# A change to a kernel

A Trainium2 kernel in Tile. Each change is traced through the code before it is run; then its result is given, and at the end why.

## The inputs

From the reference program:

~~~python
kernel_name = 'mk_decoder_preln_d1_seqx_r4_1a9427'
~~~

The reference program's inputs, by name, type and shape:

~~~text
x: float32 [8, 112, 256]
ctx_1024: float32 [8, 375, 256]
mask_Bx1xSxS2_ik1: int32 [8, 1, 112, 375]
L0_attn_Wq: float32 [256, 256]
L0_attn_bq: float32 [256]
L0_attn_Wk: float32 [256, 256]
L0_attn_bk: float32 [256]
L0_attn_Wv: float32 [256, 256]
L0_attn_bv: float32 [256]
L0_attn_Wo: float32 [256, 256]
L0_attn_bo: float32 [256]
L0_xattn_Wq: float32 [16, 16]
L0_xattn_Wk: float32 [16, 16]
L0_xattn_Wv: float32 [16, 16]
L0_xattn_Wo: float32 [256, 256]
L0_xattn_bo: float32 [256]
L0_ffn_norm_w: float32 [256]
L0_ffn_Wg: float32 [8, 256]
L0_ffn_Wq: float32 [256, 256]
L0_ffn_Wk: float32 [8, 256, 256]
L0_ffn_Wv: float32 [8, 256, 256]
L0_ffn_Wf: float32 [8, 256, 256]
L0_ffn_gnorm_w: float32 [256]
L0_ffn_Wo: float32 [256, 256]
~~~

## The kernel

This version passes the check below.

~~~python
from contextlib import ExitStack
import concourse.bass as bass
import concourse.tile as tile
from concourse import mybir
from concourse.masks import make_identity
from concourse._compat import with_exitstack
F32 = mybir.dt.float32
I32 = mybir.dt.int32
U32 = mybir.dt.uint32
AF = mybir.ActivationFunctionType
ALU = mybir.AluOpType
AX = mybir.AxisListType
B, S, D = 8, 112, 256
S2, T2, NT2 = 375, 125, 3
H, DH = 16, 16
E = 8
FH, FD = 4, 64
P = 128
EPS = 1e-5
HALF = B // 2
@with_exitstack
def decoder_layer(ctx: ExitStack, tc: tile.TileContext, t: dict, out: bass.AP):
    nc = tc.nc
    const = ctx.enter_context(tc.tile_pool(name="const", bufs=1))
    wts = ctx.enter_context(tc.tile_pool(name="wts", bufs=1))
    keep = ctx.enter_context(tc.tile_pool(name="keep", bufs=1))
    at = ctx.enter_context(tc.tile_pool(name="at", bufs=2))
    ff = ctx.enter_context(tc.tile_pool(name="ff", bufs=2))
    ps_a = ctx.enter_context(tc.tile_pool(name="ps_a", bufs=3, space=bass.MemoryType.PSUM))
    ps_o = ctx.enter_context(tc.tile_pool(name="ps_o", bufs=1, space=bass.MemoryType.PSUM))
    ps_f = ctx.enter_context(tc.tile_pool(name="ps_f", bufs=4, space=bass.MemoryType.PSUM))
    nc.scalar.preload_act_table_set("natural_log_exp_and_others")
    xs = [keep.tile([S, D], F32, tag=f"x{b}", name=f"x{b}") for b in range(B)]
    nc.sync.dma_start(xs[0], t["x"][0])
    def w2(name, eng, n=D):
        w = wts.tile([P, 2, n], F32, tag=name, name=name)
        eng.dma_start(w, t[name].rearrange("(c p) n -> p c n", p=P))
        return w
    def cols(name):
        c = const.tile([P, 2], F32, tag=name, name=name)
        nc.gpsimd.dma_start(c, t[name])
        return c
    def rows(name):
        r = const.tile([S, D], F32, tag=name, name=name)
        nc.gpsimd.dma_start(r, t[name].partition_broadcast(S))
        return r
    a_wq = w2("a_wq", nc.sync)
    a_wk = w2("a_wk", nc.sync)
    a_wv = w2("a_wv", nc.sync)
    a_bq, a_bk = cols("a_bq"), cols("a_bk")
    a_bv = rows("a_bv")
    a_wo = w2("a_wo", nc.sync)
    a_bo = rows("a_bo")
    ident = const.tile([P, P], F32, tag="ident", name="ident")
    make_identity(nc, ident)
    one_c = const.tile([P, 1], F32, tag="one_c", name="one_c")
    nc.vector.memset(one_c, 1.0)
    blk8 = const.tile([P, 8], F32, tag="blk8", name="blk8")
    blk2 = const.tile([P, 2], F32, tag="blk2", name="blk2")
    for blk, n in ((blk8, 8), (blk2, 2)):
        w = P // n
        nc.gpsimd.memset(blk, 1.0)
        nc.gpsimd.affine_select(
            out=blk, in_=blk, compare_op=ALU.is_ge, fill=0.0, base=0,
            pattern=[[-w, n]], channel_multiplier=1,
        )
        nc.gpsimd.affine_select(
            out=blk, in_=blk, compare_op=ALU.is_ge, fill=0.0, base=w - 1,
            pattern=[[w, n]], channel_multiplier=-1,
        )
    causal = const.tile([S, S], F32, tag="causal", name="causal")
    nc.gpsimd.memset(causal, 0.0)
    nc.gpsimd.affine_select(
        out=causal, in_=causal, compare_op=ALU.is_ge, fill=-1e30, base=0,
        pattern=[[-1, S]], channel_multiplier=1,
    )
    ntri = const.tile([S, S], F32, tag="ntri", name="ntri")
    csum = const.tile([S, S], F32, tag="csum", name="csum")
    for m, on, off in ((ntri, -1.0, 0.0), (csum, 0.5, -0.5)):
        nc.gpsimd.memset(m, on)
        nc.gpsimd.affine_select(
            out=m, in_=m, compare_op=ALU.is_ge, fill=off, base=0,
            pattern=[[1, S]], channel_multiplier=-1,
        )
    iota8 = const.tile([S, E], F32, tag="iota8", name="iota8")
    for e in range(E):
        nc.vector.memset(iota8[:, e : e + 1], float(e))
    bd = {}
    for name in ("c_wq", "c_wk", "c_wv"):
        m = wts.tile([P, P], F32, tag=name, name=name)
        nc.gpsimd.memset(m, 0.0)
        for h in range(8):
            sl = slice(h * DH, (h + 1) * DH)
            nc.gpsimd.dma_start(m[sl, sl], t[name])
        bd[name] = m
    for b in range(1, B):
        nc.sync.dma_start(xs[b], t["x"][b])
    c_wo = w2("c_wo", nc.sync)
    c_bo = rows("c_bo")
    f_nw, f_gw = cols("f_nw"), cols("f_gw")
    f_wg = w2("f_wg", nc.sync, E)
    f_wq = w2("f_wq", nc.sync)
    f_wo = w2("f_wo", nc.sync)
    f_wk = wts.tile([P, E, 2, D], F32, tag="f_wk", name="f_wk")
    f_wfv = wts.tile([P, E, 2, 2, D], F32, tag="f_wfv", name="f_wfv")
    def load_expert(e):
        nc.sync.dma_start(f_wk[:, e], t["f_wk"][e].rearrange("(c p) n -> p c n", p=P))
        nc.sync.dma_start(f_wfv[:, e, :, 0], t["f_wf"][e].rearrange("(c p) n -> p c n", p=P))
        nc.sync.dma_start(f_wfv[:, e, :, 1], t["f_wv"][e].rearrange("(c p) n -> p c n", p=P))
    c_m = wts.tile([P, P], F32, tag="c_m", name="c_m")
    pm = ps_a.tile([P, 512], F32, tag="pa", name="pm")
    nc.tensor.matmul(pm[:, :P], bd["c_wq"], bd["c_wk"], start=True, stop=True)
    nc.vector.tensor_copy(c_m, pm[:, :P])
    c_vo = wts.tile([P, 2, D], F32, tag="c_vo", name="c_vo")
    for c in range(2):
        pm = ps_a.tile([P, 512], F32, tag="pa", name="pm")
        nc.tensor.matmul(pm[:, :D], bd["c_wv"], c_wo[:, c, :], start=True, stop=True)
        nc.vector.tensor_copy(c_vo[:, c, :], pm[:, :D])
    def rsqrt(pool, v, tag):
        ve = pool.tile([S, 1], F32, tag=f"{tag}ve", name=f"{tag}ve")
        y = pool.tile([S, 1], F32, tag=f"{tag}y", name=f"{tag}y")
        w = pool.tile([S, 1], F32, tag=f"{tag}w", name=f"{tag}w")
        r = pool.tile([S, 1], F32, tag=f"{tag}r", name=f"{tag}r")
        nc.vector.tensor_scalar(ve, v, EPS, None, ALU.add)
        nc.scalar.activation(y, ve, AF.Ln)
        nc.scalar.activation(y, y, AF.Exp, scale=-0.5)
        nc.vector.scalar_tensor_tensor(w, y, y, ve, ALU.mult, ALU.mult)
        nc.vector.tensor_scalar(w, w, -0.5, 1.5, ALU.mult, ALU.add)
        nc.vector.tensor_tensor(r, y, w, ALU.mult)
        return r
    def moments(pool, x, tag):
        st = pool.tile([S, 6], F32, tag=f"{tag}st", name=f"{tag}st")
        mv = pool.tile([S, 2], F32, tag=f"{tag}mv", name=f"{tag}mv")
        nc.vector.bn_stats(st, x)
        nc.vector.bn_aggr(mv, st)
        return mv
    def transposed(pool, psum, ptag, src, tag, scale=None, dst=None):
        pt = psum.tile([P, 512], F32, tag=ptag, name=f"pt_{tag}")
        for c in range(2):
            nc.tensor.transpose(
                pt[:, c * S : (c + 1) * S], src[:, c * P : (c + 1) * P], ident[:S, :S]
            )
        if dst is None:
            dst = pool.tile([P, 2, S], F32, tag=tag, name=tag)
        if scale is None:
            nc.scalar.copy(dst, pt[:, : 2 * S].rearrange("p (c s) -> p c s", c=2))
        else:
            for c in range(2):
                nc.vector.tensor_scalar(
                    dst[:, c, :], pt[:, c * S : (c + 1) * S], scale[:, c : c + 1], None, ALU.mult
                )
        return dst
    def proj(psum_ap, lhs, rhs):
        for c in range(2):
            nc.tensor.matmul(psum_ap, lhs(c), rhs(c), start=(c == 0), stop=(c == 1))
    def softmax_head(ps, maskb, n, scale, nm, sums, h, tag):
        z = at.tile([S, n], F32, tag=f"{tag}z", name=f"{tag}z", bufs=3)
        nc.vector.tensor_tensor_reduce(
            z, ps, maskb, -scale, 3e38, ALU.add, ALU.min, nm[:, h : h + 1]
        )
        e = at.tile([S, n], F32, tag=f"{tag}e", name=f"{tag}e", bufs=3)
        nc.scalar.activation(
            e, z, AF.Exp, bias=nm[:, h : h + 1], scale=-1.0, accum_out=sums[:, h : h + 1]
        )
        return e
    def attn_out(po, sums, w, xin, bias, tag):
        rs = at.tile([S, H], F32, tag="rs", name="rs")
        nc.vector.reciprocal(rs, sums)
        o = at.tile([S, H, DH], F32, tag="o", name="o")
        nc.vector.tensor_tensor(
            o,
            po[:S, :D].rearrange("p (h d) -> p h d", h=H),
            rs.unsqueeze(2).to_broadcast([S, H, DH]),
            ALU.mult,
        )
        oT = transposed(at, ps_a, "pa", o.rearrange("p h d -> p (h d)"), "oT")
        py = ps_a.tile([P, 512], F32, tag="pa", name="py")
        proj(py[:S, :D], lambda c: oT[:, c, :], lambda c: w[:, c, :])
        xb = at.tile([S, D], F32, tag="xb", name="xb")
        nc.gpsimd.tensor_tensor(xb, xin, bias, ALU.add)
        nc.vector.tensor_tensor(xin, py[:S, :D], xb, ALU.add)
    def normed_T(pool, psum, ptag, x, tag):
        mv = moments(pool, x, tag)
        r = rsqrt(pool, mv[:, 1:2], tag)
        u = pool.tile([S, D], F32, tag=f"{tag}u", name=f"{tag}u")
        nc.vector.tensor_scalar(u, x, mv[:, 0:1], r, ALU.subtract, ALU.mult)
        return transposed(pool, psum, ptag, u, f"{tag}T")
    def self_attention(b):
        x = xs[b]
        hT = normed_T(at, ps_a, "pa", x, "ln")
        pq = ps_a.tile([P, 512], F32, tag="pa", name="pq")
        for m in range(2):
            proj(pq[:, m * S : (m + 1) * S], lambda c: a_wq[:, c, m * P : (m + 1) * P], lambda c: hT[:, c, :])
        qT = at.tile([P, 2, S], F32, tag="qT", name="qT")
        for m in range(2):
            nc.vector.tensor_scalar(
                qT[:, m, :], pq[:, m * S : (m + 1) * S], a_bq[:, m : m + 1], None, ALU.add
            )
        pk = ps_a.tile([P, 512], F32, tag="pa", name="pk")
        for m in range(2):
            proj(pk[:, m * S : (m + 1) * S], lambda c: a_wk[:, c, m * P : (m + 1) * P], lambda c: hT[:, c, :])
        kx = at.tile([P, 2, 8, S], F32, tag="kx", name="kx")
        for m in range(2):
            nc.vector.scalar_tensor_tensor(
                kx[:, m],
                pk[:, m * S : (m + 1) * S].unsqueeze(1).to_broadcast([P, 8, S]),
                a_bk[:, m : m + 1],
                blk8.unsqueeze(2).to_broadcast([P, 8, S]),
                ALU.add,
                ALU.mult,
            )
        pv = ps_a.tile([P, 512], F32, tag="pa", name="pv")
        proj(pv[:S, :D], lambda c: hT[:, c, :], lambda c: a_wv[:, c, :])
        v = at.tile([S, D], F32, tag="v", name="v")
        nc.vector.tensor_tensor(v, pv[:S, :D], a_bv, ALU.add)
        nm = at.tile([S, H], F32, tag="nm", name="nm")
        sums = at.tile([S, H], F32, tag="sums", name="sums")
        po = ps_o.tile([P, 512], F32, tag="po", name="po")
        for g in range(4):
            m = g // 2
            psc = ps_a.tile([P, 512], F32, tag="pa", name="psc")
            nc.tensor.matmul(
                psc[:S, : 4 * S],
                qT[:, m, :],
                kx[:, m, (g % 2) * 4 : (g % 2) * 4 + 4, :].rearrange("p h s -> p (h s)"),
                start=True,
                stop=True,
            )
            pe = ps_a.tile([P, 512], F32, tag="pa", name="pe")
            for j in range(4):
                e = softmax_head(
                    psc[:S, j * S : (j + 1) * S], causal, S, 0.25, nm, sums, 4 * g + j, "sa"
                )
                nc.tensor.transpose(pe[:S, j * S : (j + 1) * S], e, ident[:S, :S])
            eT = at.tile([S, 4, S], F32, tag="eT", name="eT")
            nc.vector.tensor_copy(eT, pe[:S, : 4 * S].rearrange("p (h s) -> p h s", h=4))
            for j in range(4):
                hs = slice((4 * g + j) * DH, (4 * g + j + 1) * DH)
                nc.tensor.matmul(po[:S, hs], eT[:, j, :], v[:, hs], start=True, stop=True)
        attn_out(po, sums, a_wo, x, a_bo, "sa")
    def cross_attention(b):
        x = xs[b]
        cx = at.tile([T2, NT2, D], F32, tag="cx", name="cx")
        nc.sync.dma_start(cx, t["ctx"][b].rearrange("(n p) d -> p n d", p=T2))
        mi = at.tile([S, S2], I32, tag="mi", name="mi")
        nc.sync.dma_start(mi, t["mask"][b])
        mb = at.tile([S, S2], F32, tag="mb", name="mb")
        nc.vector.tensor_scalar(mb, mi, 0.0, -1e20, ALU.is_equal, ALU.mult)
        cT = at.tile([P, 2, S2], F32, tag="cT", name="cT")
        for m in range(2):
            pc = ps_a.tile([P, 512], F32, tag="pa", name="pc")
            for n in range(NT2):
                nc.tensor.transpose(
                    pc[:, n * T2 : (n + 1) * T2], cx[:, n, m * P : (m + 1) * P], ident[:T2, :T2]
                )
            nc.scalar.copy(cT[:, m, :], pc[:, :S2])
        hT = normed_T(at, ps_a, "pa", x, "ln")
        pq = ps_a.tile([P, 512], F32, tag="pa", name="pq")
        for m in range(2):
            nc.tensor.matmul(pq[:, m * S : (m + 1) * S], c_m, hT[:, m, :], start=True, stop=True)
        qx = at.tile([P, 2, 8, S], F32, tag="kx", name="qx")
        for m in range(2):
            nc.vector.tensor_tensor(
                qx[:, m],
                pq[:, m * S : (m + 1) * S].unsqueeze(1).to_broadcast([P, 8, S]),
                blk8.unsqueeze(2).to_broadcast([P, 8, S]),
                ALU.mult,
            )
        nm = at.tile([S, H], F32, tag="nm", name="nm")
        sums = at.tile([S, H], F32, tag="sums", name="sums")
        po = ps_o.tile([P, 512], F32, tag="po", name="po")
        for h in range(H):
            m = h // 8
            psc = ps_a.tile([P, 512], F32, tag="pa", name="psc")
            nc.tensor.matmul(psc[:S, :S2], qx[:, m, h % 8, :], cT[:, m, :], start=True, stop=True)
            e = softmax_head(psc[:S, :S2], mb, S2, 1.0 / 16.0, nm, sums, h, "ca")
            pe = ps_a.tile([P, 512], F32, tag="pa", name="pe")
            for n in range(NT2):
                nc.tensor.transpose(
                    pe[:T2, n * S : (n + 1) * S], e[:, n * T2 : (n + 1) * T2], ident[:S, :S]
                )
            eT = at.tile([T2, NT2, S], F32, tag="ceT", name="ceT")
            src = pe[:T2, : NT2 * S].rearrange("p (n s) -> p n s", n=NT2)
            if h % 2:
                nc.scalar.copy(eT, src)
            else:
                nc.vector.tensor_copy(eT, src)
            hs = slice(h * DH, (h + 1) * DH)
            for n in range(NT2):
                nc.tensor.matmul(
                    po[:S, hs], eT[:, n, :], cx[:, n, hs], start=(n == 0), stop=(n == NT2 - 1)
                )
        attn_out(po, sums, c_vo, x, c_bo, "ca")
    def log_sigmoid(src, p, n, tag):
        a = ff.tile([p, n], F32, tag=f"{tag}a", name=f"{tag}a")
        nc.scalar.activation(a, src, AF.Abs)
        nc.scalar.activation(a, a, AF.Exp, scale=-1.0)
        nc.scalar.activation(a, a, AF.Ln, bias=one_c[:p])
        nc.vector.scalar_tensor_tensor(a, src, 0.0, a, ALU.min, ALU.subtract)
        return a
    def route(b, xnT):
        pl = ps_f.tile([P, 512], F32, tag="pf", name="pl")
        proj(pl[:S, :E], lambda c: xnT(c), lambda c: f_wg[:, c, :])
        def small(name, n=E, dt=F32):
            return ff.tile([S, n], dt, tag=name, name=name)
        nmx, sm = small("nmx", 1), small("sm", 1)
        nc.vector.tensor_reduce(nmx, pl[:S, :E], AX.X, ALU.max, negate=True)
        s = small("s")
        nc.scalar.activation(s, pl[:S, :E], AF.Exp, bias=nmx, accum_out=sm)
        nc.vector.reciprocal(sm, sm)
        nc.vector.tensor_scalar(s, s, sm, None, ALU.mult)
        m8, i8, if8 = small("m8"), small("i8", E, U32), small("if8", 2)
        nc.vector.max(m8, s)
        nc.vector.max_index(i8, m8, s)
        nc.vector.tensor_copy(if8, i8[:, 0:2])
        sel = small("sel")
        nc.vector.tensor_scalar(sel, iota8, if8[:, 0:1], None, ALU.is_equal)
        nc.vector.scalar_tensor_tensor(sel, iota8, if8[:, 1:2], sel, ALU.is_equal, ALU.add)
        den = small("den", 1)
        nc.vector.tensor_tensor(den, m8[:, 0:1], m8[:, 1:2], ALU.add)
        nc.vector.reciprocal(den, den)
        rw = keep.tile([S, E], F32, tag=f"rw{b}", name=f"rw{b}")
        nc.vector.scalar_tensor_tensor(rw, s, den, sel, ALU.mult, ALU.mult)
        sel8 = keep.tile([S, E], F32, tag=f"sel8{b}", name=f"sel8{b}")
        nc.vector.tensor_scalar(sel8, sel, 0.125, None, ALU.mult)
        return rw, sel8
    def ffn_half(hf):
        bs = range(hf * HALF, (hf + 1) * HALF)
        N = HALF * S
        xnT = ff.tile([P, 2, N], F32, tag="xnT", name=f"xnT{hf}")
        rws, qxs, accs = {}, {}, {}
        for i, b in enumerate(bs):
            tok = slice(i * S, (i + 1) * S)
            mv = moments(ff, xs[b], "fl")
            r = rsqrt(ff, mv[:, 1:2], "fl")
            ms = ff.tile([S, 1], F32, tag="ms", name="ms")
            nc.vector.scalar_tensor_tensor(ms, r, r, mv[:, 1:2], ALU.mult, ALU.mult)
            r2 = rsqrt(ff, ms, "fm")
            nc.vector.tensor_tensor(r2, r, r2, ALU.mult)
            u = ff.tile([S, D], F32, tag="fu", name="fu")
            nc.vector.tensor_scalar(u, xs[b], mv[:, 0:1], r2, ALU.subtract, ALU.mult)
            transposed(ff, ps_f, "pf", u, "fuT", scale=f_nw, dst=xnT[:, :, tok])
            rws[b] = route(b, lambda c: xnT[:, c, tok])
        def swish_T(w, m, name):
            pk = ps_f.tile([P, 512], F32, tag="pf", name=name)
            proj(pk[:, :N], lambda c: w(c, m), lambda c: xnT[:, c, :])
            sg = log_sigmoid(pk[:, :N], P, N, "k")
            nc.scalar.activation(sg, sg, AF.Exp)
            return pk[:, :N], sg
        qall = ff.tile([P, 2, N], F32, tag="kT", name=f"qall{hf}")
        for m in range(2):
            pk, sg = swish_T(lambda c, m: f_wq[:, c, m * P : (m + 1) * P], m, "pfq")
            nc.vector.tensor_tensor(qall[:, m, :], pk, sg, ALU.mult)
        for i, b in enumerate(bs):
            q = keep.tile([P, 2, 2, S], F32, tag=f"qx{i}", name=f"qx{b}")
            for m in range(2):
                nc.gpsimd.tensor_tensor(
                    q[:, m],
                    qall[:, m, i * S : (i + 1) * S].unsqueeze(1).to_broadcast([P, 2, S]),
                    blk2.unsqueeze(2).to_broadcast([P, 2, S]),
                    ALU.mult,
                )
            qxs[b] = q
            accs[b] = keep.tile([S, D], F32, tag=f"acc{i}", name=f"acc{b}")
        for e in range(E):
            kT = ff.tile([P, 2, N], F32, tag="kT", name=f"kT{hf}_{e}")
            for m in range(2):
                pk, sg = swish_T(lambda c, m: f_wk[:, e, c, m * P : (m + 1) * P], m, "pfk")
                nc.vector.tensor_tensor(kT[:, m, :], pk, sg, ALU.mult)
            for i, b in enumerate(bs):
                tok = slice(i * S, (i + 1) * S)
                slots(
                    b, e, lambda c: xnT[:, c, tok], lambda m: kT[:, m, tok], qxs[b], *rws[b], accs[b]
                )
        for b in bs:
            ffn_out(b, accs[b])
    def slots(b, e, xnT, kT, qx, rw, sel8, acc):
        pfv = ps_f.tile([P, 512], F32, tag="pf", name="pfv")
        proj(pfv[:S, :], lambda c: xnT(c), lambda c: f_wfv[:, e, c].rearrange("p k n -> p (k n)"))
        ls = log_sigmoid(pfv[:S, :D], S, D, "f")
        v = ff.tile([S, D], F32, tag="fv", name="fv")
        nc.scalar.copy(v, pfv[:S, D:])
        cm = ff.tile([S, S], F32, tag="cm", name="cm")
        nc.gpsimd.tensor_scalar(cm, csum, sel8[:, e : e + 1], 1.0, ALU.mult, ALU.mult)
        pg = ps_f.tile([P, 512], F32, tag="pf", name="pg")
        nc.tensor.matmul(pg[:S, :D], cm, ls, start=True, stop=True)
        dec = ff.tile([S, D], F32, tag="dec", name="dec")
        nc.scalar.activation(dec, pg[:S, :D], AF.Exp)
        inv = ff.tile([S, D], F32, tag="inv", name="inv")
        nc.scalar.activation(inv, pg[:S, :D], AF.Exp, scale=-1.0)
        nc.scalar.activation(ls, ls, AF.Exp, scale=sel8[:, e : e + 1])
        sn = ff.tile([S, D], F32, tag="sn", name="sn")
        nc.vector.scalar_tensor_tensor(sn, ls, 1.0, inv, ALU.subtract, ALU.mult)
        sT = transposed(ff, ps_f, "pf", sn, "sT")
        def masked_products(name, lhs, rhs):
            pp = ps_f.tile([P, 512], F32, tag="pf", name=f"p{name}")
            for m in range(2):
                nc.tensor.matmul(
                    pp[:S, m * 2 * S : (m + 1) * 2 * S],
                    lhs(m),
                    rhs[:, m].rearrange("p r s -> p (r s)"),
                    start=True,
                    stop=True,
                )
            r = ff.tile([S, FH, S], F32, tag=name, name=name)
            nc.vector.tensor_tensor(
                r,
                pp[:S, : FH * S].rearrange("p (h s) -> p h s", h=FH),
                ntri.unsqueeze(1).to_broadcast([S, FH, S]),
                ALU.mult,
            )
            return r
        def apply(name, w, vals):
            po = ps_f.tile([P, 512], F32, tag="pf", name=name)
            for h in range(FH):
                hs = slice(h * FD, (h + 1) * FD)
                nc.tensor.matmul(po[:S, hs], w[:, h, :], vals[:, hs], start=True, stop=True)
            return po[:S, :D]
        aT = masked_products("aT", kT, qx)
        pok = apply("pok", aT, sn)
        ok = ff.tile([S, FH, FD], F32, tag="ok", name="ok")
        okf = ok.rearrange("p h m -> p (h m)")
        nc.vector.tensor_tensor(okf, pok, dec, ALU.mult)
        mx = ff.tile([S, FH], F32, tag="mx", name="mx")
        nc.vector.tensor_reduce(mx, ok, AX.X, ALU.max)
        nc.gpsimd.tensor_tensor(ok, ok, mx.unsqueeze(2).to_broadcast([S, FH, FD]), ALU.subtract)
        nc.scalar.activation(okf, okf, AF.Exp)
        fac = ff.tile([S, FH], F32, tag="fac", name="fac")
        nc.vector.tensor_reduce(fac, ok, AX.X, ALU.add)
        nc.vector.reciprocal(fac, fac)
        nc.vector.tensor_scalar(fac, fac, rw[:, e : e + 1], None, ALU.mult)
        qg = ff.tile([S, FH, FD], F32, tag="qg", name="qg")
        qgf = qg.rearrange("p h m -> p (h m)")
        nc.gpsimd.tensor_tensor(qgf, okf, dec, ALU.mult)
        nc.gpsimd.tensor_tensor(qg, qg, fac.unsqueeze(2).to_broadcast([S, FH, FD]), ALU.mult)
        pt = ps_f.tile([P, 512], F32, tag="pf", name="ptq")
        for m in range(2):
            nc.tensor.transpose(pt[:, m * S : (m + 1) * S], qgf[:, m * P : (m + 1) * P], ident[:S, :S])
        qgx = ff.tile([P, 2, 2, S], F32, tag="qgx", name="qgx")
        for m in range(2):
            nc.vector.tensor_tensor(
                qgx[:, m],
                pt[:, m * S : (m + 1) * S].unsqueeze(1).to_broadcast([P, 2, S]),
                blk2.unsqueeze(2).to_broadcast([P, 2, S]),
                ALU.mult,
            )
        tT = masked_products("tT", lambda m: sT[:, m, :], qgx)
        pov = apply("pov", tT, v)
        if e == 0:
            nc.vector.tensor_copy(acc, pov)
        else:
            nc.vector.tensor_tensor(acc, pov, acc, ALU.add)
    def ffn_out(b, acc):
        mv = moments(ff, acc, "go")
        ms = ff.tile([S, 1], F32, tag="ms", name="ms")
        nc.vector.scalar_tensor_tensor(ms, mv[:, 0:1], mv[:, 0:1], mv[:, 1:2], ALU.mult, ALU.add)
        r = rsqrt(ff, ms, "go")
        y = ff.tile([S, D], F32, tag="fu", name="y")
        nc.vector.tensor_scalar(y, acc, r, None, ALU.mult)
        yT = transposed(ff, ps_f, "pf", y, "yT", scale=f_gw)
        py = ps_f.tile([P, 512], F32, tag="pf", name="pfy")
        proj(py[:S, :D], lambda c: yT[:, c, :], lambda c: f_wo[:, c, :])
        o = ff.tile([S, D], F32, tag="fo", name="fo")
        nc.vector.tensor_tensor(o, py[:S, :D], xs[b], ALU.add)
        nc.sync.dma_start(out[b], o)
    for b in range(B):
        self_attention(b)
        cross_attention(b)
        if b < 2:
            for e in range(b * 4, b * 4 + 4):
                load_expert(e)
        if b == HALF:
            ffn_half(0)
    ffn_half(1)
def kernel(**inputs):
    import numpy as np
    import concourse.bacc as bacc
    from concourse.bass_utils import run_bass_kernel_spmd
    i = {k: np.asarray(v) for k, v in inputs.items()}
    column = lambda v: v.reshape(2, P).T
    arrays = {
        "x": i["x"],
        "ctx": i["ctx_1024"],
        "mask": i["mask_Bx1xSxS2_ik1"].reshape(B, S, S2),
        "a_wq": i["L0_attn_Wq"],
        "a_wk": i["L0_attn_Wk"],
        "a_wv": i["L0_attn_Wv"],
        "a_wo": i["L0_attn_Wo"],
        "a_bq": column(i["L0_attn_bq"]),
        "a_bk": column(i["L0_attn_bk"]),
        "a_bv": i["L0_attn_bv"],
        "a_bo": i["L0_attn_bo"],
        "c_wq": i["L0_xattn_Wq"],
        "c_wk": i["L0_xattn_Wk"],
        "c_wv": i["L0_xattn_Wv"],
        "c_wo": i["L0_xattn_Wo"].T,
        "c_bo": i["L0_xattn_bo"],
        "f_nw": column(i["L0_ffn_norm_w"]),
        "f_wg": i["L0_ffn_Wg"].T,
        "f_wq": i["L0_ffn_Wq"].T,
        "f_wk": i["L0_ffn_Wk"].transpose(0, 2, 1),
        "f_wv": i["L0_ffn_Wv"].transpose(0, 2, 1),
        "f_wf": i["L0_ffn_Wf"].transpose(0, 2, 1),
        "f_gw": column(i["L0_ffn_gnorm_w"]),
        "f_wo": i["L0_ffn_Wo"].T,
    }
    arrays = {k: np.ascontiguousarray(v) for k, v in arrays.items()}
    nc = bacc.Bacc("TRN2", target_bir_lowering=False, num_devices=1)
    args = {
        k: nc.dram_tensor(f"in_{k}", v.shape, mybir.dt.from_np(v.dtype), kind="ExternalInput").ap()
        for k, v in arrays.items()
    }
    out = nc.dram_tensor("out_0", (B, S, D), F32, kind="ExternalOutput").ap()
    with tile.TileContext(nc) as tc:
        decoder_layer(tc, args, out)
    r = run_bass_kernel_spmd(nc, [{f"in_{k}": v for k, v in arrays.items()}], core_ids=[0])
    return r.results[0]["out_0"]
~~~

## The check

Each version is built for the chip and then run in the instruction-level simulator with its race detector on. The run must end, and the outputs must be finite and agree with the reference within bounds. A version can fail by a data race, a semaphore race, a deadlock, NaN or inf, wrong values, a read of memory that it has not written, or a refusal by the build. The simulator fills memory that was never written with NaN and refuses most reads of bytes that still belong to an earlier tile. Tile gives a tile its slot at its first write; tiles of one tag take their slots in the order in which the code first writes them, while other ready work may be reordered; a deadlock over slots is found when the kernel is built.

## Change 1, to the kernel above

~~~diff
--- before.py
+++ after.py
@@ -18,6 +18,18 @@
 P = 128
 EPS = 1e-5
 HALF = B // 2
+DEPTH = 3
+def interleaved(gens, depth):
+    gens, live = iter(gens), []
+    while True:
+        while len(live) < depth and (g := next(gens, None)) is not None:
+            live.append(g)
+        if not live:
+            return
+        for g in list(live):
+            if next(g, live) is live:
+                live.remove(g)
+            yield
 @with_exitstack
 def decoder_layer(ctx: ExitStack, tc: tile.TileContext, t: dict, out: bass.AP):
     nc = tc.nc
@@ -26,9 +38,8 @@
     keep = ctx.enter_context(tc.tile_pool(name="keep", bufs=1))
     at = ctx.enter_context(tc.tile_pool(name="at", bufs=2))
     ff = ctx.enter_context(tc.tile_pool(name="ff", bufs=2))
-    ps_a = ctx.enter_context(tc.tile_pool(name="ps_a", bufs=3, space=bass.MemoryType.PSUM))
-    ps_o = ctx.enter_context(tc.tile_pool(name="ps_o", bufs=1, space=bass.MemoryType.PSUM))
-    ps_f = ctx.enter_context(tc.tile_pool(name="ps_f", bufs=4, space=bass.MemoryType.PSUM))
+    ps = ctx.enter_context(tc.tile_pool(name="ps", bufs=6, space=bass.MemoryType.PSUM))
+    ps_o = ctx.enter_context(tc.tile_pool(name="ps_o", bufs=2, space=bass.MemoryType.PSUM))
     nc.scalar.preload_act_table_set("natural_log_exp_and_others")
     xs = [keep.tile([S, D], F32, tag=f"x{b}", name=f"x{b}") for b in range(B)]
     nc.sync.dma_start(xs[0], t["x"][0])
@@ -108,12 +119,12 @@
         nc.sync.dma_start(f_wfv[:, e, :, 0], t["f_wf"][e].rearrange("(c p) n -> p c n", p=P))
         nc.sync.dma_start(f_wfv[:, e, :, 1], t["f_wv"][e].rearrange("(c p) n -> p c n", p=P))
     c_m = wts.tile([P, P], F32, tag="c_m", name="c_m")
-    pm = ps_a.tile([P, 512], F32, tag="pa", name="pm")
+    pm = ps.tile([P, 512], F32, tag="ps", name="pm")
     nc.tensor.matmul(pm[:, :P], bd["c_wq"], bd["c_wk"], start=True, stop=True)
     nc.vector.tensor_copy(c_m, pm[:, :P])
     c_vo = wts.tile([P, 2, D], F32, tag="c_vo", name="c_vo")
     for c in range(2):
-        pm = ps_a.tile([P, 512], F32, tag="pa", name="pm")
+        pm = ps.tile([P, 512], F32, tag="ps", name="pm")
         nc.tensor.matmul(pm[:, :D], bd["c_wv"], c_wo[:, c, :], start=True, stop=True)
         nc.vector.tensor_copy(c_vo[:, c, :], pm[:, :D])
     def rsqrt(pool, v, tag):
@@ -134,8 +145,8 @@
         nc.vector.bn_stats(st, x)
         nc.vector.bn_aggr(mv, st)
         return mv
-    def transposed(pool, psum, ptag, src, tag, scale=None, dst=None):
-        pt = psum.tile([P, 512], F32, tag=ptag, name=f"pt_{tag}")
+    def transposed(pool, src, tag, scale=None, dst=None):
+        pt = ps.tile([P, 512], F32, tag="ps", name=f"pt_{tag}")
         for c in range(2):
             nc.tensor.transpose(
                 pt[:, c * S : (c + 1) * S], src[:, c * P : (c + 1) * P], ident[:S, :S]
@@ -153,12 +164,12 @@
     def proj(psum_ap, lhs, rhs):
         for c in range(2):
             nc.tensor.matmul(psum_ap, lhs(c), rhs(c), start=(c == 0), stop=(c == 1))
-    def softmax_head(ps, maskb, n, scale, nm, sums, h, tag):
-        z = at.tile([S, n], F32, tag=f"{tag}z", name=f"{tag}z", bufs=3)
+    def softmax_head(scores, maskb, n, scale, nm, sums, h, tag, bufs):
+        z = at.tile([S, n], F32, tag=f"{tag}z", name=f"{tag}z", bufs=bufs)
         nc.vector.tensor_tensor_reduce(
-            z, ps, maskb, -scale, 3e38, ALU.add, ALU.min, nm[:, h : h + 1]
+            z, scores, maskb, -scale, 3e38, ALU.add, ALU.min, nm[:, h : h + 1]
         )
-        e = at.tile([S, n], F32, tag=f"{tag}e", name=f"{tag}e", bufs=3)
+        e = at.tile([S, n], F32, tag=f"{tag}e", name=f"{tag}e", bufs=bufs)
         nc.scalar.activation(
             e, z, AF.Exp, bias=nm[:, h : h + 1], scale=-1.0, accum_out=sums[:, h : h + 1]
         )
@@ -173,22 +184,22 @@
             rs.unsqueeze(2).to_broadcast([S, H, DH]),
             ALU.mult,
         )
-        oT = transposed(at, ps_a, "pa", o.rearrange("p h d -> p (h d)"), "oT")
-        py = ps_a.tile([P, 512], F32, tag="pa", name="py")
+        oT = transposed(at, o.rearrange("p h d -> p (h d)"), "oT")
+        py = ps.tile([P, 512], F32, tag="ps", name="py")
         proj(py[:S, :D], lambda c: oT[:, c, :], lambda c: w[:, c, :])
         xb = at.tile([S, D], F32, tag="xb", name="xb")
         nc.gpsimd.tensor_tensor(xb, xin, bias, ALU.add)
         nc.vector.tensor_tensor(xin, py[:S, :D], xb, ALU.add)
-    def normed_T(pool, psum, ptag, x, tag):
+    def normed_T(pool, x, tag):
         mv = moments(pool, x, tag)
         r = rsqrt(pool, mv[:, 1:2], tag)
         u = pool.tile([S, D], F32, tag=f"{tag}u", name=f"{tag}u")
         nc.vector.tensor_scalar(u, x, mv[:, 0:1], r, ALU.subtract, ALU.mult)
-        return transposed(pool, psum, ptag, u, f"{tag}T")
+        return transposed(pool, u, f"{tag}T")
     def self_attention(b):
         x = xs[b]
-        hT = normed_T(at, ps_a, "pa", x, "ln")
-        pq = ps_a.tile([P, 512], F32, tag="pa", name="pq")
+        hT = normed_T(at, x, "ln")
+        pq = ps.tile([P, 512], F32, tag="ps", name="pq")
         for m in range(2):
             proj(pq[:, m * S : (m + 1) * S], lambda c: a_wq[:, c, m * P : (m + 1) * P], lambda c: hT[:, c, :])
         qT = at.tile([P, 2, S], F32, tag="qT", name="qT")
@@ -196,47 +207,57 @@
             nc.vector.tensor_scalar(
                 qT[:, m, :], pq[:, m * S : (m + 1) * S], a_bq[:, m : m + 1], None, ALU.add
             )
-        pk = ps_a.tile([P, 512], F32, tag="pa", name="pk")
+        pk = ps.tile([P, 512], F32, tag="ps", name="pk")
         for m in range(2):
             proj(pk[:, m * S : (m + 1) * S], lambda c: a_wk[:, c, m * P : (m + 1) * P], lambda c: hT[:, c, :])
-        kx = at.tile([P, 2, 8, S], F32, tag="kx", name="kx")
-        for m in range(2):
+        kxs = []
+        for m in range(2):
+            kx = at.tile([P, 8, S], F32, tag="kx", name="kx", bufs=3)
             nc.vector.scalar_tensor_tensor(
-                kx[:, m],
+                kx,
                 pk[:, m * S : (m + 1) * S].unsqueeze(1).to_broadcast([P, 8, S]),
                 a_bk[:, m : m + 1],
                 blk8.unsqueeze(2).to_broadcast([P, 8, S]),
                 ALU.add,
                 ALU.mult,
             )
-        pv = ps_a.tile([P, 512], F32, tag="pa", name="pv")
+            kxs.append(kx)
+        pv = ps.tile([P, 512], F32, tag="ps", name="pv")
         proj(pv[:S, :D], lambda c: hT[:, c, :], lambda c: a_wv[:, c, :])
         v = at.tile([S, D], F32, tag="v", name="v")
         nc.vector.tensor_tensor(v, pv[:S, :D], a_bv, ALU.add)
+        yield
         nm = at.tile([S, H], F32, tag="nm", name="nm")
         sums = at.tile([S, H], F32, tag="sums", name="sums")
         po = ps_o.tile([P, 512], F32, tag="po", name="po")
-        for g in range(4):
+        def group(g):
             m = g // 2
-            psc = ps_a.tile([P, 512], F32, tag="pa", name="psc")
+            psc = ps.tile([P, 512], F32, tag="ps", name="psc")
             nc.tensor.matmul(
                 psc[:S, : 4 * S],
                 qT[:, m, :],
-                kx[:, m, (g % 2) * 4 : (g % 2) * 4 + 4, :].rearrange("p h s -> p (h s)"),
+                kxs[m][:, (g % 2) * 4 : (g % 2) * 4 + 4, :].rearrange("p h s -> p (h s)"),
                 start=True,
                 stop=True,
             )
-            pe = ps_a.tile([P, 512], F32, tag="pa", name="pe")
+            yield
+            es = [
+                softmax_head(
+                    psc[:S, j * S : (j + 1) * S], causal, S, 0.25, nm, sums, 4 * g + j, "sa", 6
+                )
+                for j in range(4)
+            ]
+            yield
+            pe = ps.tile([P, 512], F32, tag="ps", name="pe")
             for j in range(4):
-                e = softmax_head(
-                    psc[:S, j * S : (j + 1) * S], causal, S, 0.25, nm, sums, 4 * g + j, "sa"
-                )
-                nc.tensor.transpose(pe[:S, j * S : (j + 1) * S], e, ident[:S, :S])
+                nc.tensor.transpose(pe[:S, j * S : (j + 1) * S], es[j], ident[:S, :S])
             eT = at.tile([S, 4, S], F32, tag="eT", name="eT")
             nc.vector.tensor_copy(eT, pe[:S, : 4 * S].rearrange("p (h s) -> p h s", h=4))
+            yield
             for j in range(4):
                 hs = slice((4 * g + j) * DH, (4 * g + j + 1) * DH)
                 nc.tensor.matmul(po[:S, hs], eT[:, j, :], v[:, hs], start=True, stop=True)
+        yield from interleaved((group(g) for g in range(4)), 2)
         attn_out(po, sums, a_wo, x, a_bo, "sa")
     def cross_attention(b):
         x = xs[b]
@@ -248,33 +269,38 @@
         nc.vector.tensor_scalar(mb, mi, 0.0, -1e20, ALU.is_equal, ALU.mult)
         cT = at.tile([P, 2, S2], F32, tag="cT", name="cT")
         for m in range(2):
-            pc = ps_a.tile([P, 512], F32, tag="pa", name="pc")
+            pc = ps.tile([P, 512], F32, tag="ps", name="pc")
             for n in range(NT2):
                 nc.tensor.transpose(
                     pc[:, n * T2 : (n + 1) * T2], cx[:, n, m * P : (m + 1) * P], ident[:T2, :T2]
                 )
             nc.scalar.copy(cT[:, m, :], pc[:, :S2])
-        hT = normed_T(at, ps_a, "pa", x, "ln")
-        pq = ps_a.tile([P, 512], F32, tag="pa", name="pq")
+        yield
+        hT = normed_T(at, x, "ln")
+        pq = ps.tile([P, 512], F32, tag="ps", name="pq")
         for m in range(2):
             nc.tensor.matmul(pq[:, m * S : (m + 1) * S], c_m, hT[:, m, :], start=True, stop=True)
-        qx = at.tile([P, 2, 8, S], F32, tag="kx", name="qx")
-        for m in range(2):
+        qxs = []
+        for m in range(2):
+            qx = at.tile([P, 8, S], F32, tag="kx", name="qx", bufs=3)
             nc.vector.tensor_tensor(
-                qx[:, m],
+                qx,
                 pq[:, m * S : (m + 1) * S].unsqueeze(1).to_broadcast([P, 8, S]),
                 blk8.unsqueeze(2).to_broadcast([P, 8, S]),
                 ALU.mult,
             )
+            qxs.append(qx)
+        yield
         nm = at.tile([S, H], F32, tag="nm", name="nm")
         sums = at.tile([S, H], F32, tag="sums", name="sums")
         po = ps_o.tile([P, 512], F32, tag="po", name="po")
-        for h in range(H):
+        def head(h):
             m = h // 8
-            psc = ps_a.tile([P, 512], F32, tag="pa", name="psc")
-            nc.tensor.matmul(psc[:S, :S2], qx[:, m, h % 8, :], cT[:, m, :], start=True, stop=True)
-            e = softmax_head(psc[:S, :S2], mb, S2, 1.0 / 16.0, nm, sums, h, "ca")
-            pe = ps_a.tile([P, 512], F32, tag="pa", name="pe")
+            psc = ps.tile([P, 512], F32, tag="ps", name="psc")
+            nc.tensor.matmul(psc[:S, :S2], qxs[m][:, h % 8, :], cT[:, m, :], start=True, stop=True)
+            e = softmax_head(psc[:S, :S2], mb, S2, 1.0 / 16.0, nm, sums, h, "ca", 3)
+            yield
+            pe = ps.tile([P, 512], F32, tag="ps", name="pe")
             for n in range(NT2):
                 nc.tensor.transpose(
                     pe[:T2, n * S : (n + 1) * S], e[:, n * T2 : (n + 1) * T2], ident[:S, :S]
@@ -285,11 +311,13 @@
                 nc.scalar.copy(eT, src)
             else:
                 nc.vector.tensor_copy(eT, src)
+            yield
             hs = slice(h * DH, (h + 1) * DH)
             for n in range(NT2):
                 nc.tensor.matmul(
                     po[:S, hs], eT[:, n, :], cx[:, n, hs], start=(n == 0), stop=(n == NT2 - 1)
                 )
+        yield from interleaved((head(h) for h in range(H)), 3)
         attn_out(po, sums, c_vo, x, c_bo, "ca")
     def log_sigmoid(src, p, n, tag):
         a = ff.tile([p, n], F32, tag=f"{tag}a", name=f"{tag}a")
@@ -299,7 +327,7 @@
         nc.vector.scalar_tensor_tensor(a, src, 0.0, a, ALU.min, ALU.subtract)
         return a
     def route(b, xnT):
-        pl = ps_f.tile([P, 512], F32, tag="pf", name="pl")
+        pl = ps.tile([P, 512], F32, tag="ps", name="pl")
         proj(pl[:S, :E], lambda c: xnT(c), lambda c: f_wg[:, c, :])
         def small(name, n=E, dt=F32):
             return ff.tile([S, n], dt, tag=name, name=name)
@@ -339,10 +367,11 @@
             nc.vector.tensor_tensor(r2, r, r2, ALU.mult)
             u = ff.tile([S, D], F32, tag="fu", name="fu")
             nc.vector.tensor_scalar(u, xs[b], mv[:, 0:1], r2, ALU.subtract, ALU.mult)
-            transposed(ff, ps_f, "pf", u, "fuT", scale=f_nw, dst=xnT[:, :, tok])
+            transposed(ff, u, "fuT", scale=f_nw, dst=xnT[:, :, tok])
             rws[b] = route(b, lambda c: xnT[:, c, tok])
+            yield
         def swish_T(w, m, name):
-            pk = ps_f.tile([P, 512], F32, tag="pf", name=name)
+            pk = ps.tile([P, 512], F32, tag="ps", name=name)
             proj(pk[:, :N], lambda c: w(c, m), lambda c: xnT[:, c, :])
             sg = log_sigmoid(pk[:, :N], P, N, "k")
             nc.scalar.activation(sg, sg, AF.Exp)
@@ -362,27 +391,36 @@
                 )
             qxs[b] = q
             accs[b] = keep.tile([S, D], F32, tag=f"acc{i}", name=f"acc{b}")
-        for e in range(E):
+        yield
+        def keys(e):
             kT = ff.tile([P, 2, N], F32, tag="kT", name=f"kT{hf}_{e}")
             for m in range(2):
                 pk, sg = swish_T(lambda c, m: f_wk[:, e, c, m * P : (m + 1) * P], m, "pfk")
                 nc.vector.tensor_tensor(kT[:, m, :], pk, sg, ALU.mult)
-            for i, b in enumerate(bs):
-                tok = slice(i * S, (i + 1) * S)
-                slots(
-                    b, e, lambda c: xnT[:, c, tok], lambda m: kT[:, m, tok], qxs[b], *rws[b], accs[b]
-                )
+            return kT
+        def units():
+            kT = keys(0)
+            for e in range(E):
+                cur = kT
+                for i, b in enumerate(bs):
+                    tok = slice(i * S, (i + 1) * S)
+                    yield slots(b, e, xnT[:, :, tok], cur[:, :, tok], qxs[b], *rws[b], accs[b])
+                    if i == 1 and e + 1 < E:
+                        kT = keys(e + 1)
+        yield from interleaved(units(), DEPTH)
         for b in bs:
             ffn_out(b, accs[b])
+            yield
     def slots(b, e, xnT, kT, qx, rw, sel8, acc):
-        pfv = ps_f.tile([P, 512], F32, tag="pf", name="pfv")
-        proj(pfv[:S, :], lambda c: xnT(c), lambda c: f_wfv[:, e, c].rearrange("p k n -> p (k n)"))
+        pfv = ps.tile([P, 512], F32, tag="ps", name="pfv")
+        proj(pfv[:S, :], lambda c: xnT[:, c, :], lambda c: f_wfv[:, e, c].rearrange("p k n -> p (k n)"))
         ls = log_sigmoid(pfv[:S, :D], S, D, "f")
         v = ff.tile([S, D], F32, tag="fv", name="fv")
         nc.scalar.copy(v, pfv[:S, D:])
+        yield
         cm = ff.tile([S, S], F32, tag="cm", name="cm")
         nc.gpsimd.tensor_scalar(cm, csum, sel8[:, e : e + 1], 1.0, ALU.mult, ALU.mult)
-        pg = ps_f.tile([P, 512], F32, tag="pf", name="pg")
+        pg = ps.tile([P, 512], F32, tag="ps", name="pg")
         nc.tensor.matmul(pg[:S, :D], cm, ls, start=True, stop=True)
         dec = ff.tile([S, D], F32, tag="dec", name="dec")
         nc.scalar.activation(dec, pg[:S, :D], AF.Exp)
@@ -391,9 +429,10 @@
         nc.scalar.activation(ls, ls, AF.Exp, scale=sel8[:, e : e + 1])
         sn = ff.tile([S, D], F32, tag="sn", name="sn")
         nc.vector.scalar_tensor_tensor(sn, ls, 1.0, inv, ALU.subtract, ALU.mult)
-        sT = transposed(ff, ps_f, "pf", sn, "sT")
+        yield
+        sT = transposed(ff, sn, "sT")
         def masked_products(name, lhs, rhs):
-            pp = ps_f.tile([P, 512], F32, tag="pf", name=f"p{name}")
+            pp = ps.tile([P, 512], F32, tag="ps", name=f"p{name}")
             for m in range(2):
                 nc.tensor.matmul(
                     pp[:S, m * 2 * S : (m + 1) * 2 * S],
@@ -411,12 +450,13 @@
             )
             return r
         def apply(name, w, vals):
-            po = ps_f.tile([P, 512], F32, tag="pf", name=name)
+            po = ps.tile([P, 512], F32, tag="ps", name=name)
             for h in range(FH):
                 hs = slice(h * FD, (h + 1) * FD)
                 nc.tensor.matmul(po[:S, hs], w[:, h, :], vals[:, hs], start=True, stop=True)
             return po[:S, :D]
-        aT = masked_products("aT", kT, qx)
+        aT = masked_products("aT", lambda m: kT[:, m, :], qx)
+        yield
         pok = apply("pok", aT, sn)
         ok = ff.tile([S, FH, FD], F32, tag="ok", name="ok")
         okf = ok.rearrange("p h m -> p (h m)")
@@ -433,7 +473,8 @@
         qgf = qg.rearrange("p h m -> p (h m)")
         nc.gpsimd.tensor_tensor(qgf, okf, dec, ALU.mult)
         nc.gpsimd.tensor_tensor(qg, qg, fac.unsqueeze(2).to_broadcast([S, FH, FD]), ALU.mult)
-        pt = ps_f.tile([P, 512], F32, tag="pf", name="ptq")
+        yield
+        pt = ps.tile([P, 512], F32, tag="ps", name="ptq")
         for m in range(2):
             nc.tensor.transpose(pt[:, m * S : (m + 1) * S], qgf[:, m * P : (m + 1) * P], ident[:S, :S])
         qgx = ff.tile([P, 2, 2, S], F32, tag="qgx", name="qgx")
@@ -444,7 +485,9 @@
                 blk2.unsqueeze(2).to_broadcast([P, 2, S]),
                 ALU.mult,
             )
+        yield
         tT = masked_products("tT", lambda m: sT[:, m, :], qgx)
+        yield
         pov = apply("pov", tT, v)
         if e == 0:
             nc.vector.tensor_copy(acc, pov)
@@ -457,21 +500,25 @@
         r = rsqrt(ff, ms, "go")
         y = ff.tile([S, D], F32, tag="fu", name="y")
         nc.vector.tensor_scalar(y, acc, r, None, ALU.mult)
-        yT = transposed(ff, ps_f, "pf", y, "yT", scale=f_gw)
-        py = ps_f.tile([P, 512], F32, tag="pf", name="pfy")
+        yT = transposed(ff, y, "yT", scale=f_gw)
+        py = ps.tile([P, 512], F32, tag="ps", name="pfy")
         proj(py[:S, :D], lambda c: yT[:, c, :], lambda c: f_wo[:, c, :])
         o = ff.tile([S, D], F32, tag="fo", name="fo")
         nc.vector.tensor_tensor(o, py[:S, :D], xs[b], ALU.add)
         nc.sync.dma_start(out[b], o)
-    for b in range(B):
-        self_attention(b)
-        cross_attention(b)
+    def attention(b):
+        yield from self_attention(b)
+        yield from cross_attention(b)
         if b < 2:
             for e in range(b * 4, b * 4 + 4):
                 load_expert(e)
-        if b == HALF:
-            ffn_half(0)
-    ffn_half(1)
+    def run(gen):
+        for _ in gen:
+            pass
+    run(interleaved((attention(b) for b in range(HALF)), 2))
+    second = interleaved((attention(b) for b in range(HALF, B)), 1)
+    run(interleaved([second, ffn_half(0)], 2))
+    run(ffn_half(1))
 def kernel(**inputs):
     import numpy as np
     import concourse.bacc as bacc
~~~

### Trace

1. The diff, hunk by hunk.
- `DEPTH = 3` and `interleaved`: a round-robin over Python generators, which sets the order in which instructions are traced.
- Pools: `ps_a` (3), `ps_o` (1) and `ps_f` (4) become `ps` (6, tag `ps`) and `ps_o` (2, tag `po`).
- `pm`, `transposed`, `normed_T`, `attn_out`: moved to tag `ps`.
- `softmax_head`: `z` and `e` take `bufs`, 6 for `sa` and 3 for `ca`.
- `self_attention`: `kx` is split into two `[P, 8, S]` tiles, tag `kx`, `bufs=3`; groups become generators at depth 2.
- `cross_attention`: `qx` is split likewise; heads run at depth 3.
- `ffn_half`: `keys`, `units`; `slots` units run at depth `DEPTH`.
- `slots`: six `yield`s; `xnT` and `kT` become sliced operands; pool `ff` keeps `bufs=2`.
- Driver: batches 0 to 3 at depth 2, then batches 4 to 7 at depth 1 beside `ffn_half(0)`, then `ffn_half(1)`.

2. `interleaved`. `next(g, live) is live` is true only on exhaustion, since a bare `yield` gives None. `live` is refilled only at the head of a round, and `list(live)` is a copy, so removal is safe. With depth 3, three generators are fetched before any of them runs. A generator of `slots` does no work until its first `next`.

3. PSUM space. A `[P, 512]` fp32 tile is 2048 bytes, one bank. 6 + 2 = 8 banks, and the Trainium skill's PSUM page gives 8 per partition. It fits exactly. SBUF: `kx` goes from 2 × 7168 = 14336 to 3 × 3584 = 10752 bytes; `saz` and `sae` go from 3 to 6 slots of 448 bytes each, at most +2688. The net is a reduction, so space closes.

4. `kx` with two batches. Order of first writes: A0, A1, B0, B1, then the `qx` tiles. With 3 slots B1 waits for A0, read last by A's groups 0 and 1. Does a `ps` tile of A's groups wait behind one of B that needs B1? After `kx` B writes only `pv`, which does not read `kx`; the first `psc` reading B1 is B's group 2, traced after A's group 1. `qxB1` waits for `qxA0`, last read by A's head 7; B's head 8 comes later. This closes.

5. `sae` with 6 slots. Trace order of the `e` tiles is A0×4, B0×4, A1×4, B1×4, then `pe` of A0. The third tile of B0 waits for A0's transposes. The `ps` tiles traced before `pe` A0 are four `psc`, needing no `e`; four held plus one is 5 of 6. `pe` A0 reads only A0's tiles, which have slots. It can run, and frees them for the rest. Closed.

6. `cae` with 3 slots, six heads in flight: A0, B0, A1, B1, A2, B2, each writing `psc`, `z`, `e` before `pe` A0. `e` of B1 waits for `pe` A0. Six `psc` fill `ps`; is one free for `pe` A0? `z` of A0 is read by the Exp into `e` A0, then free, so the three later `z` tiles get slots and their `psc` tiles are released by `tensor_tensor_reduce`. `pe` A0 finds a slot. Closed.

7. `po`: at most two tiles are open, with 2 slots. Each is started and finished per column slice; cross heads use disjoint columns `hs`. Could three open accumulations in one bank damage each other? The three matmuls over `n` of one head are traced together between yields, so within `po` the group of a head finishes before the next head's begins; the Trainium skill states that MATMULs start and complete in program order. Interleaving by the scheduler of ready matmuls touching the same tile would be held by the tracked write order. No fault is found.

8. `kT`: the order is `qall`, `kT0`, `kT1`, ... in 2 slots. For the first fetch, unit 0 and unit 1 are yielded, and resuming for unit 2 runs `keys(1)`. That needs `qall` released, read only by the gpsimd multiplies. `keys(2)` is traced when unit 6 is fetched, after units 3 to 5 ended, so unit 3's read of `kT0` precedes. `cur` is bound before the slice. Closed. Expert weights 0 to 7 are loaded in batches 0 and 1, before `ffn_half(0)`.

9. `slots`, the first three units A, B, C (e = 0, b = 0, 1, 2). They advance in lockstep:
- round 1: `pfv`, `ls`, `v` for A, B, C;
- round 2: `cm`, `pg`, `dec`, `inv`, `sn` for A, B, C;
- round 3: `sT`, `aT` for A, B, C;
- round 4: `pok` and on for A, B, C.
Batches 4 to 7 add `ps` tiles between these but do not alter this relative order.

10. The tag `fa` (`ls`) has 2 slots. `ls` of C waits for A's last read, `scalar_tensor_tensor(sn, ls, ...)` in round 2. `pg` of A precedes `pg` of C in tag `ps`, and needs only A's `ls` and `cm`. It proceeds, so `ls` is not circular. `fv`: `v` of C waits for A's `pov`; it holds `pfv` of C in a bank meanwhile. `dec` of C waits for A's `qg` product in round 4; it holds `pg` of C. Neither by itself gates an earlier first write by data dependencies.

11. The tag `sn` has 2 slots: `sn = ff.tile([S, D], F32, tag="sn", name="sn")`, pool `bufs=2`. Slots go to A and B. C's `scalar_tensor_tensor(sn, ls, 1.0, inv, ...)` needs A's `sn` released. A's readers are `sT = transposed(ff, sn, "sT")` in round 3 and `pok = apply("pok", aT, sn)` in round 4. So C's `sn` waits for A's `pok` matmuls.

12. Can A's `pok` run first? It writes `po = ps.tile([P, 512], F32, tag="ps", name=name)`. In round 3 C traces `transposed`, whose first write is the transpose into `pt`, also tag `ps`, with `src` = C's `sn`. That tile's first write comes before A's `pok` in tag `ps`. Under the stated rule that tiles of one tag are first written in code order, A's `pok` waits for C's `pt`, C's `pt` waits for C's `sn`, and C's `sn` waits for A's `pok`. That is a cycle.

13. Could reordering of other ready work break it? No: every link is a data dependency, a slot release or the first-write order of a tag. More free banks would not help, since it is the order in `ps` that binds. In the passing kernel one unit's `sn` is finished by its `pok` before the next unit is traced, so the cycle is absent there. It recurs in each group of three units.

14. Weighing. Attention closes at its counts, and space closes. The cycle over `sn` and `ps` is met in the first three units of `ffn_half(0)`, is independent of timing, and is found when slots are assigned at build. Races or wrong values would need a built kernel. The forecast is a deadlock.

Verdict before the run: it deadlocks (chance of passing: 4 in 100).

### Result

The version deadlocked.

~~~text
DeadlockException: Deadlock detected!
Tile cx_5105 (needed by I-5106, InstDMACopy from kernel.py::265) is waiting for a slot of tag 'cx' (without tag= or offset=, a tile's tag is its name) of pool 'at' (bufs=2); all of that tag's slots are held by cx_2791, cx_3935.
Tile mb_5109 (needed by I-5110, InstTensorScalarPtr from kernel.py::269) is waiting for a slot of tag 'mb' (without tag= or offset=, a tile's tag is its name) of pool 'at' (bufs=2); all of that tag's slots are held by mb_2795, mb_3939.
Tile fv_2595 (needed by I-2596, InstTensorCopy from kernel.py::419) is waiting for a slot of tag 'fv' (without tag= or offset=, a tile's tag is its name) of pool 'ff' (bufs=2); all of that tag's slots are held by fv_2564, fv_2581.
Tile dec_2631 (needed by I-2632, InstActivation from kernel.py::426) is waiting for a slot of tag 'dec' (without tag= or offset=, a tile's tag is its name) of pool 'ff' (bufs=2); all of that tag's slots are held by dec_2605, dec_2618.
Tile cm_3011 (needed by I-3012, InstTensorScalarPtr from kernel.py::422) is waiting for a slot of tag 'cm' (without tag= or offset=, a tile's tag is its name) of pool 'ff' (bufs=2); all of that tag's slots are held by cm_2977, cm_2994.
If the tiles on a line above must be live at the same time, raise bufs= for their tag or give some of them another tag.
  line 561, in kernel: with tile.TileContext(nc) as tc:
~~~

## Trying a fix

Steps 10 to 12 found it: three units over 2-slot tags of `ff`. The message shows the third unit's fv_2595 and dec_2631 behind the first two units' tiles; cm, cx and mb queue up behind. `DEPTH` must match `bufs=2`; SBUF is too full for third slots throughout.

~~~diff
--- before.py
+++ after.py
@@ -19,5 +19,5 @@
 EPS = 1e-5
 HALF = B // 2
-DEPTH = 3
+DEPTH = 2
 def interleaved(gens, depth):
     gens, live = iter(gens), []
~~~

Two units advance in lockstep and end in the same round, so every tile of `slots` finds a slot whose earlier readers are all traced before it. No `ps` tile stays open across a yield there, and `keys(1)` follows units 0 and 1. No space is added. The risk left is attention beside `ffn_half(0)`: `sae` and `ceT` still wait on later-traced readers, holding few of the 6 banks. A hidden race is less likely. Chance of passing: 87 in 100.

The patched version passed the check.

The run confirms that two units in flight build and agree with the reference; it was not run on a chip. The patch cures the fault and gives up the third unit's overlap. "`DEPTH` must match `bufs=2`" is too strong: more `bufs` on the tags that a unit holds across a yield is another place. "SBUF is too full for third slots throughout" rests on no printed total.

## Why change 1 failed

The deciding rules are that a slot frees only after its tile's last read and, from the check's description, that one tag's first writes keep code order. A slot wait is harmless while the reads that free the slot are traced earlier; when they come later, the shared tag `ps` makes it circular if a `ps` tile whose first write needs the waiting tile stands ahead of a `ps` tile that those reads need, as the third unit's `pt` stands ahead of the first unit's `pok`.

In the passing kernel each call of `slots` was traced to its end before the next began, so those reads always came earlier. With `DEPTH = 2` they do again.

On a chip. The build stops while the instructions are being ordered, so no program exists and nothing reaches a chip.

The trace in hindsight. Steps 9, 11 and 12 decided it, and they hold: the passing run changes only `DEPTH`, the number of units in lockstep.

Step 11 picks `sn`, a tag without a line in the message. The third unit's blocked tiles named there belong to the tags that step 10 set aside with "Neither by itself gates an earlier first write". In the code `sn` is computed from `ls` and `inv`, not from `dec` or `v`, so that dismissal stands as far as data dependencies go. The run does not isolate one tag, since the lower depth relieves them all.

The build stopped with units of `ffn_half(0)` blocked, as step 14 forecast. The patched version leaves the attention's `bufs` and depths alone, and its pass bears out the closures of steps 4 to 7.

To carry over. When units are interleaved to depth n, compare `bufs` of every tag a unit holds across a yield with n, and check whether the read that frees the oldest slot sits, in a shared tag such as `ps`, behind a newer unit's tile whose first write needs the tile that waits for the slot.
